# A change to a kernel

A Trainium2 kernel in Tile for eight cores. Each change is traced through the code before it is run; then its result is given, and at the end why.

## The inputs

From the reference program:

~~~python
kernel_name = 'mk_seq_postln_d1_jaxref_r8_7f47a7'
~~~

The reference program's inputs, by name, type and shape, before any split over the cores:

~~~text
L0_attn_x_BSE: bfloat16 [4, 1024, 128]
L0_attn_w_q: bfloat16 [128, 16, 64]
L0_attn_w_k: bfloat16 [128, 16, 64]
L0_attn_w_v: bfloat16 [128, 16, 64]
L0_attn_w_o: bfloat16 [128, 16, 64]
L0_ffn_W_exp: bfloat16 [128, 512]
L0_ffn_b_exp: bfloat16 [512]
L0_ffn_up_weights: bfloat16 [9, 256, 2, 2]
L0_ffn_up_bias: bfloat16 [512]
L0_ffn_down_weights: bfloat16 [9, 256, 2, 2]
L0_ffn_W_con: bfloat16 [512, 128]
L0_ffn_b_con: bfloat16 [128]
L0_ffn_down_bias: bfloat16 [128]
~~~

## The kernel

This version passes the check below.

~~~python
from contextlib import ExitStack
import concourse.bass as bass
from concourse import mybir
from concourse.libnrt import PhysicalAddress, get_dma_mask_from_physical, logical_to_physical_core_id
from concourse.masks import make_identity
BF = mybir.dt.bfloat16
F32 = mybir.dt.float32
I32 = mybir.dt.int32
ALU = mybir.AluOpType
ACT = mybir.ActivationFunctionType
AX = mybir.AxisListType
PSUM = bass.MemoryType.PSUM
EPS = 1e-5
EROOT = (0.03564453125, (128 * EPS) ** 0.5 - 0.03564453125)
RG = [list(range(8))]
def input_shard_spec():
    return {
        "L0_attn_x_BSE": (("core_a", "core_b"), None, None),
        "L0_attn_w_q": (None, "hbm", None),
        "L0_attn_w_k": (None, "hbm", None),
        "L0_attn_w_v": (None, "hbm", None),
        "L0_attn_w_o": (None, "hbm", None),
    }
def kernel(tc, ins, outs):
    nc = tc.nc
    out = outs[0]
    x = ins["L0_attn_x_BSE"]
    with ExitStack() as es:
        cst = es.enter_context(tc.tile_pool(name="cst", bufs=1))
        wrk = es.enter_context(tc.tile_pool(name="wrk", bufs=4))
        ptp = es.enter_context(tc.tile_pool(name="ptp", bufs=6))
        sps = es.enter_context(tc.tile_pool(name="sps", bufs=2, space=PSUM))
        ops = es.enter_context(tc.tile_pool(name="ops", bufs=2, space=PSUM))
        mps = es.enter_context(tc.tile_pool(name="mps", bufs=2, space=PSUM))
        def misc(name="misc", dt=F32):
            nmisc[0] += 1
            early = nmisc[0] <= 10 and nmisc[0] % 2 == 0
            return (ops if early else mps).tile([128, 512] if dt == F32 else [128, 1024], dt, name=name, tag="o" if early else "misc")
        nmisc = [0]
        ident = cst.tile([128, 128], BF, name="ident")
        make_identity(nc, ident[:])
        xk = cst.tile([128, 8, 128], BF, name="xk")
        wq = cst.tile([128, 512], BF, name="wq")
        wk = cst.tile([128, 512], BF, name="wk")
        wv = cst.tile([128, 512], BF, name="wv")
        wo = cst.tile([128, 512], BF, name="wo")
        def load_heads(eng, dst, key):
            eng.dma_start(out=dst[:], in_=ins[key][:, :, :].rearrange("e h k -> e (h k)"))
        nc.sync.dma_start(out=xk[:, 0:2, :], in_=x[0, 0:256, :].rearrange("(j p) d -> p j d", p=128))
        load_heads(nc.scalar, wk, "L0_attn_w_k")
        load_heads(nc.sync, wq, "L0_attn_w_q")
        load_heads(nc.scalar, wv, "L0_attn_w_v")
        nc.sync.dma_start(out=xk[:, 2:8, :], in_=x[0, 256:1024, :].rearrange("(j p) d -> p j d", p=128))
        load_heads(nc.sync, wo, "L0_attn_w_o")
        rank = nc.sync.partition_id()
        pid = nc.partition_id()
        par = pid % 2
        chunk = pid // 2
        other = chunk * 2 + (1 - par)
        nc.scalar.preload_act_table(ACT.Exp)
        wz = cst.tile([128, 128], BF, name="wz")
        nc.vector.memset(wz[:], 0.0)
        va = cst.tile([128, 8, 8, 65], BF, name="va")
        nc.gpsimd.memset(va[:, :, :, 64:65], 1.0)
        bw = [ins["L0_ffn_up_weights"], ins["L0_ffn_down_weights"]]
        wst = [cst.tile([128, 2, 2 ** s * 4], BF, name=f"wst{s}") for s in range(7)]
        for s in range(7):
            r = 2 ** s
            n = 64 // r
            for side in range(2):
                src = bw[side][s, bass.ds(chunk * 64, 64), :, :].rearrange("(n w) a b -> n (w a b)", w=r)
                nc.sync.dma_start(out=wst[s][:, side, :], in_=src.unsqueeze(1).to_broadcast([n, 2 * r, 4 * r]))
        w7 = cst.tile([128, 2, 2, 4], BF, name="w7")
        w8 = cst.tile([128, 2, 2, 4], BF, name="w8")
        for side in range(2):
            nc.sync.dma_start(out=w7[:, side, :, :], in_=bw[side][7, :, :, :].rearrange("(n p) a b -> p n (a b)", p=128))
            nc.sync.dma_start(out=w8[:, side, :, :], in_=bw[side][8, :, :, :].rearrange("(n p) a b -> p n (a b)", p=128))
        wexp = cst.tile([128, 128], BF, name="wexp")
        nc.sync.dma_start(out=wexp[:], in_=ins["L0_ffn_W_exp"][:, bass.ds(chunk * 128, 128)])
        wcon = cst.tile([128, 4, 128], BF, name="wcon")
        nc.sync.dma_start(out=wcon[:], in_=ins["L0_ffn_W_con"][:, :].rearrange("(c p) d -> p c d", p=128))
        bexp = cst.tile([128, 1], BF, name="bexp")
        upb = cst.tile([128, 4], BF, name="upb")
        brow = cst.tile([128, 129], BF, name="brow")
        nc.gpsimd.memset(brow[:], 0.0)
        nc.gpsimd.memset(brow[0:1, 128:129], EROOT[0])
        nc.gpsimd.memset(brow[32:33, 128:129], EROOT[1])
        with nc.allow_non_contiguous_dma(reason="small bias columns"):
            nc.sync.dma_start(out=bexp[:], in_=ins["L0_ffn_b_exp"][bass.ds(chunk * 128, 128)].rearrange("(p o) -> p o", o=1))
            nc.sync.dma_start(out=upb[:], in_=ins["L0_ffn_up_bias"][:].rearrange("(c p) -> p c", p=128))
        nc.sync.dma_start(out=brow[0:1, 0:128], in_=ins["L0_ffn_b_con"][:].rearrange("(o d) -> o d", o=1))
        nc.sync.dma_start(out=brow[1:2, 0:128], in_=ins["L0_ffn_down_bias"][:].rearrange("(o d) -> o d", o=1))
        cent = cst.tile([128, 128], BF, name="cent")
        nc.gpsimd.tensor_scalar(out=cent[:], in0=ident[:], scalar1=1.0, scalar2=-1.0 / 128, op0=ALU.mult, op1=ALU.add)
        hcent = cst.tile([128, 128], BF, name="hcent")
        nc.gpsimd.tensor_scalar(out=hcent[:], in0=ident[:], scalar1=0.5, scalar2=-1.0 / 256, op0=ALU.mult, op1=ALU.add)
        nhalf = cst.tile([128, 4], F32, name="nhalf")
        nc.gpsimd.memset(nhalf[:], -0.5)
        ones2 = cst.tile([128, 128], BF, name="ones2")
        nc.gpsimd.memset(ones2[:], 1.0)
        xT = cst.tile([128, 1024], BF, name="xT")
        qT = cst.tile([128, 4, 1024], BF, name="qT")
        kT = cst.tile([128, 4, 1024], BF, name="kT")
        def evac(eng, dst, src):
            if eng == "a":
                nc.scalar.copy(dst, src)
            else:
                nc.vector.tensor_copy(dst, src)
        def proj_x(t, eng):
            ps = misc("xtp", BF)
            for b in range(2):
                nc.tensor.transpose(ps[:, b * 128:(b + 1) * 128], xk[:, 2 * t + b, :], ident[:])
            evac(eng, xT[:, 256 * t:256 * t + 256], ps[:, 0:256])
        def proj_qk(t, w, dst, hp0, n, eng):
            ps = misc("qkp")
            for i in range(n):
                hp = hp0 + i
                nc.tensor.matmul(ps[:, i * 256:(i + 1) * 256], lhsT=w[:, hp * 128:(hp + 1) * 128], rhs=xT[:, 256 * t:256 * t + 256], start=True, stop=True)
            evac(eng, dst[:, hp0:hp0 + n, 256 * t:256 * t + 256], ps[:, 0:n * 256].rearrange("p (n q) -> p n q", n=n))
        def proj_v(j, eng):
            ps = misc("vp")
            nc.tensor.matmul(ps[:], lhsT=xT[:, j * 128:(j + 1) * 128], rhs=wv[:], start=True, stop=True)
            evac(eng, va[:, j, :, 0:64], ps[:].rearrange("p (h k) -> p h k", h=8))
        woT = cst.tile([128, 4, 128], BF, name="woT")
        def proj_wo():
            ps = misc("wop")
            for c in range(4):
                nc.tensor.matmul(ps[:, c * 128:(c + 1) * 128], lhsT=wo[:, c * 128:(c + 1) * 128], rhs=cent[:], start=True, stop=True)
            nc.vector.tensor_copy(woT[:].rearrange("p a b -> p (a b)"), ps[:])
        def projections(t):
            e = "v"
            return [
                lambda: proj_x(t, e),
                lambda: proj_qk(t, wq, qT, 0, 2, e),
                lambda: proj_qk(t, wk, kT, 0, 2, e),
                lambda: proj_v(2 * t, e),
                lambda: proj_v(2 * t + 1, e),
                lambda: proj_qk(t, wq, qT, 2, 2, e),
                lambda: proj_qk(t, wk, kT, 2, 2, e),
            ]
        class Unit:
            pass
        units = []
        for t in range(4):
            for hp in range(4):
                order = list(range(t))
                order.insert(0 if t == 1 and hp == 3 else min(t, 1), None)
                for k, jp in enumerate(order):
                    u = Unit()
                    u.t, u.hp, u.jp = t, hp, jp
                    u.diag = jp is None
                    u.first = k == 0
                    u.last = k == t
                    units.append(u)
        def s_mm(u):
            t, hp = u.t, u.hp
            ps = sps.tile([128, 2, 512], F32, name="s", tag="s")
            p = ptp.tile([128, 2, 512], BF, name="pt", tag="pt")
            def mm(dst, hh, j, q0, n):
                r0 = hh * 64
                nc.tensor.matmul(dst, lhsT=kT[r0:r0 + 64, hp, j * 128:(j + 1) * 128], rhs=qT[r0:r0 + 64, hp, q0:q0 + n], start=True, stop=True, skip_group_check=True)
            if u.diag:
                for hh in range(2):
                    mm(ps[:, hh, 0:256], hh, 2 * t, 256 * t, 256)
                for hh in range(2):
                    mm(ps[:, hh, 256:384], hh, 2 * t + 1, 256 * t + 128, 128)
                nc.scalar.activation(p[:, :, 0:384], ps[:, :, 0:384], ACT.Exp, scale=0.125)
                pm = p[:].rearrange("p h (b q) -> p h b q", q=128)[:, :, 0::2, :]
                nc.gpsimd.affine_select(out=pm, in_=pm, pattern=[[0, 2], [0, 2], [1, 128]], compare_op=ALU.is_ge, fill=0.0, base=0, channel_multiplier=-1)
            else:
                for b in range(2):
                    for hh in range(2):
                        mm(ps[:, hh, b * 256:(b + 1) * 256], hh, 2 * u.jp + b, 256 * t, 256)
                nc.scalar.activation(p[:], ps[:], ACT.Exp, scale=0.125)
            u.p = p
        rall = cst.tile([128, 4, 4, 2, 2], F32, name="rall")
        ot = [cst.tile([128, 4, 256], BF, name=f"ot{t}") for t in range(2)]
        obox = {}
        def av_mm(u):
            t, hp = u.t, u.hp
            if u.first:
                obox[(t, hp)] = ops.tile([128, 512], F32, name="o", tag="o")
            o = obox[(t, hp)][:, 0:260].rearrange("p (a b c) -> p a b c", a=2, b=2)
            blocks = []
            for hh in range(2):
                if u.diag:
                    blocks += [(0, hh, 2 * t, 0), (1, hh, 2 * t, 128), (1, hh, 2 * t + 1, 256)]
                else:
                    blocks += [(qt, hh, 2 * u.jp + b, b * 256 + qt * 128) for b in range(2) for qt in range(2)]
            for i, (qt, hh, j, c0) in enumerate(blocks):
                nc.tensor.matmul(o[:, qt, hh, :], lhsT=u.p[:, hh, c0:c0 + 128], rhs=va[:, j, 2 * hp + hh, :], start=(u.first and i == 0), stop=u.last, skip_group_check=True)
            if u.last:
                r = rall[:, t, hp, :, :]
                nc.vector.reciprocal(r, o[:, :, :, 64])
                on = wrk.tile([128, 2, 2, 64], BF, name="on", tag="on")
                nc.vector.tensor_tensor(out=on[:], in0=o[:, :, :, 0:64], in1=r.unsqueeze(3).to_broadcast([128, 2, 2, 64]), op=ALU.mult)
                u.on = on
        def o_transpose(*us):
            ps = misc("otp", BF)
            for i, u in enumerate(us):
                for qt in range(2):
                    nc.tensor.transpose(ps[:, i * 256 + qt * 128:i * 256 + (qt + 1) * 128], u.on[:, qt, :, :].rearrange("p h k -> p (h k)"), ident[:])
            t, hp, n = us[0].t, us[0].hp, len(us)
            nc.vector.tensor_copy(ot[t % 2][:, hp:hp + n, :].rearrange("p a b -> p (a b)"), ps[:, 0:n * 256])
        ysend = [cst.tile([128, 128], BF, name=f"ysend{t}") for t in range(4)]
        yrecv = [cst.tile([128, 8, 128], BF, name=f"yrecv{t}") for t in range(3)]
        ylast = cst.tile([128, 128], BF, name="ylast")
        fown = cst.tile([128, 2], BF, name="fown")
        nc.gpsimd.memset(fown[:], 0.0)
        flast = cst.tile([128, 8, 2], BF, name="flast")
        yown = [cst.tile([128, 128], F32, name=f"yown{t}") for t in range(4)]
        pre = [cst.tile([128, 129], F32, name=f"pre{t}") for t in range(4)]
        for t in range(4):
            nc.gpsimd.memset(pre[t][:, 128:129], (128 * EPS) ** 0.5)
        x1T = cst.tile([128, 512], BF, name="x1T")
        fsend = cst.tile([128, 512], BF, name="fsend")
        frecv = cst.tile([128, 8, 512], BF, name="frecv")
        fevery = cst.tile([128, 8, 512], BF, name="fevery")
        fcount = cst.tile([1, 1], I32, name="fcount")
        fm = cst.tile([128, 1], BF, name="fm")
        onec = cst.tile([128, 1], BF, name="onec")
        nc.gpsimd.memset(onec[:], 1.0)
        wsend = cst.tile([128, 260], BF, name="wsend")
        nc.gpsimd.memset(wsend[:], 0.0)
        wall = cst.tile([128, 8, 260], BF, name="wall")
        every = [cst.tile([128, 8, 128], BF, name=f"every{t}") for t in range(4)]
        for t in range(4):
            nc.vector.memset(every[t][:], 0.0)
        class Norm:
            def __init__(self, srcs):
                n = self.n = len(srcs)
                self.srcs = srcs
                self.st = wrk.tile([128, n, 6], F32, name="st", tag=f"st{n}")
                self.mv = wrk.tile([128, n, 2], F32, name="mv", tag=f"mv{n}")
                self.ve = wrk.tile([128, n], F32, name="ve", tag=f"ve{n}")
                self.rs = wrk.tile([128, n], F32, name="rs", tag=f"rs{n}")
            def stats(self, i):
                nc.vector.bn_stats(out=self.st[:, i, :], in_=self.srcs[i])
            def aggr(self, i):
                nc.vector.bn_aggr(out=self.mv[:, i, :], in_=self.st[:, i, :])
            def rstd(self):
                nc.vector.tensor_scalar_add(self.ve[:], self.mv[:, :, 1], EPS)
                nc.gpsimd.tensor_tensor(self.rs[:], self.ve[:], nhalf[:, 0:self.n], op=ALU.pow)
            def apply(self, i, dst):
                nc.vector.tensor_scalar(out=dst, in0=self.srcs[i], scalar1=self.mv[:, i, 0:1], scalar2=self.rs[:, i:i + 1], op0=ALU.subtract, op1=ALU.mult)
        class CNorm:
            def __init__(self, srcs):
                n = self.n = len(srcs)
                self.srcs = srcs
                self.sq = wrk.tile([128, n], F32, name="sq", tag=f"sq{n}")
                self.rs = wrk.tile([128, n], F32, name="rs", tag=f"rs{n}")
            def square(self, i, on_act):
                if on_act:
                    junk = wrk.tile([128, 129], BF, name="junk", tag="junka")
                    nc.scalar.activation(junk[:], self.srcs[i], ACT.Square, accum_out=self.sq[:, i:i + 1])
                else:
                    junk = wrk.tile([128, 129], BF, name="junk", tag="junkv")
                    nc.vector.scalar_tensor_tensor(out=junk[:], in0=self.srcs[i], scalar=1.0, in1=self.srcs[i], op0=ALU.mult, op1=ALU.mult, accum_out=self.sq[:, i:i + 1])
            def rstd(self):
                nc.gpsimd.tensor_tensor(self.rs[:], self.sq[:], nhalf[:, 0:self.n], op=ALU.pow)
            def apply(self, i, dst):
                nc.vector.tensor_scalar(out=dst, in0=self.srcs[i][:, 0:128], scalar1=self.rs[:, i:i + 1], scalar2=128 ** 0.5, op0=ALU.mult, op1=ALU.mult)
        def ln_stats(srcs):
            a = Norm(srcs)
            for i in range(a.n):
                a.stats(i)
            for i in range(a.n):
                a.aggr(i)
            a.rstd()
            return a
        def ln_apply(a, dsts):
            for i, d in enumerate(dsts):
                a.apply(i, d)
        with tc.collective(replica_groups=RG, shared_outs=[wall[:]] + [b[:] for b in yrecv[:3]] + [e[:] for e in every] + [frecv[:], fevery[:], ylast[:], flast[:]], sems=12) as cc:
            def bcast(dst, src, k):
                inc = cc.remote_dma_broadcast_einops(dst[:], src[:], remote_sem=cc.sems[k], repeat="R p f -> S p R f")
                cc.wait_inc(cc.sems[k], inc, acquire=[dst[:]])
            def route(arm, rank):
                phys = logical_to_physical_core_id(arm.logical - arm.logical % 8 + rank, arm.node_id_4)
                pa = PhysicalAddress.from_phys(phys, node_id=arm.node_id_4)
                return dict(pid=pa.pnc, routing_id=pa.rid, dma_engine_mask=get_dma_mask_from_physical(int(arm) % 128, phys))
            def arrivals(arm, ranks):
                me = int(arm) % 128
                base = arm.logical - arm.logical % 8
                return sum(get_dma_mask_from_physical(logical_to_physical_core_id(base + r, arm.node_id_4), me).bit_count() for r in ranks)
            def y_mm(y, t, hp):
                for qt in range(2):
                    yq = y[:, qt * 128:(qt + 1) * 128]
                    if hp is None:
                        lh = xT[:, 256 * t:256 * t + 256].rearrange("p (q two) -> p two q", two=2)[:, qt, :]
                        nc.tensor.matmul(yq, lhsT=lh, rhs=hcent[:], start=(qt == 0), stop=False, skip_group_check=True)
                    else:
                        lh = ot[t % 2][:, hp, :].rearrange("p (q two) -> p two q", two=2)[:, qt, :]
                        nc.tensor.matmul(yq, lhsT=lh, rhs=woT[:, hp, :], start=False, stop=(hp == 3), skip_group_check=True)
            def finish_t(t):
                y = misc("y")
                y_mm(y, t, None)
                for hp in range(4):
                    y_mm(y, t, hp)
                send_t(t, y)
                nc.vector.tensor_copy(yown[t][:], y[:, bass.ds(par * 128, 128)])
            def flags():
                rf = rall[:].rearrange("p t a b c -> p (t a b c)")
                g1 = wrk.tile([128, 64], F32, name="g1", tag="g1")
                g2 = wrk.tile([128, 64], F32, name="g2", tag="g2")
                nc.vector.tensor_scalar(out=g1[:], in0=rf, scalar1=1e-30, scalar2=None, op0=ALU.is_ge)
                nc.vector.scalar_tensor_tensor(out=g2[:], in0=rf, scalar=1e30, in1=g1[:], op0=ALU.is_le, op1=ALU.mult)
                nc.vector.tensor_reduce(out=fown[:, 0:1], in_=g2[:], axis=AX.X, op=ALU.min)
            def send_t(t, y):
                nc.vector.tensor_copy(ysend[t][:], y[:, bass.ds((1 - par) * 128, 128)])
                bcast(yrecv[t], ysend[t], t)
            def swap_last(y):
                nc.vector.tensor_copy(ysend[3][:], y[:, bass.ds((1 - par) * 128, 128)])
                nc.vector.tensor_copy(yown[3][:], y[:, bass.ds(par * 128, 128)])
                for arm in tc.SwitchCoreId([mybir.EngineType.Pool]):
                    peer = arm.logical % 8 ^ 1
                    cc.remote_dma(ylast[:], ysend[3][:], remote_sem=cc.sems[3], **route(arm, peer))
                    cc.wait_inc(cc.sems[3], arrivals(arm, [peer]), acquire=[ylast[:]])
                flags()
                bcast(flast, fown, 11)
            def recv_last():
                nc.vector.tensor_tensor(out=pre[3][:, 0:128], in0=yown[3][:], in1=ylast[:], op=ALU.add)
            def recv_t(t):
                nc.vector.tensor_tensor(out=pre[t][:, 0:128], in0=yown[t][:], in1=yrecv[t][:, bass.ds(other, 1), :].rearrange("p o d -> p (o d)"), op=ALU.add)
            def store(t, eng):
                ov = out[:, :, :].rearrange("b (t p two) d -> t p b (two d)", t=4, two=2)
                eng.dma_start(out=ov[t], in_=every[t][:].rearrange("p (b two) d -> p b (two d)", two=2))
            n1 = {}
            def norm1_stats():
                a = n1[0] = CNorm([pre[t][:] for t in range(3)])
                for t in range(3):
                    a.square(t, False)
                a.rstd()
            def count_flags():
                ps = misc("cnt")
                nc.tensor.matmul(ps[0:1, 0:1], lhsT=fm[:], rhs=onec[:], start=True, stop=True)
                nc.vector.tensor_copy(fcount[:], ps[0:1, 0:1])
            def exact_attention():
                qrow = cst.tile([128, 1], F32, name="qrow")
                krow = cst.tile([128, 1024], F32, name="krow")
                pen = cst.tile([128, 2, 1024], F32, name="pen")
                sf = cst.tile([128, 1024], F32, name="sf")
                pf = cst.tile([128, 1024], BF, name="pf")
                ptf = cst.tile([128, 8, 128], BF, name="ptf")
                qs = cst.tile([128, 256], BF, name="qs")
                ks = cst.tile([128, 1024], BF, name="ks")
                vs = cst.tile([128, 8, 2, 64], BF, name="vs")
                ws = cst.tile([128, 128], BF, name="ws")
                xs = cst.tile([128, 256], BF, name="xs")
                onf = cst.tile([128, 2, 64], BF, name="onf")
                otf = cst.tile([128, 128], BF, name="otf")
                yall = cst.tile([128, 4, 2, 128], F32, name="yall")
                sc = cst.tile([128, 4], F32, name="sc")
                ya = cst.tile([128, 4, 128], F32, name="ya")
                gf = cst.tile([128, 4, 512], BF, name="gf")
                gs = cst.tile([128, 5, 128], BF, name="gs")
                ofa = cst.tile([128, 512], BF, name="ofa")
                nc.gpsimd.iota(krow[:], pattern=[[1, 1024]], base=0, channel_multiplier=0, allow_small_or_imprecise_dtypes=True)
                nc.gpsimd.iota(qrow[:], pattern=[[0, 1]], base=0, channel_multiplier=2, allow_small_or_imprecise_dtypes=True)
                def rows(ap, qt):
                    return ap.rearrange("p (q two) -> p two q", two=2)[:, qt, :]
                for ti in range(4):
                    nc.vector.tensor_copy(xs[:], xT[:, bass.ds(ti * 256, 256)])
                    for qt in range(2):
                        y = misc("yf")
                        nc.tensor.matmul(y[:, 0:128], lhsT=rows(xs[:], qt), rhs=hcent[:], start=True, stop=True)
                        nc.vector.tensor_copy(yall[:, bass.ds(ti, 1), qt, :].rearrange("p o d -> p (o d)"), y[:, 0:128])
                        nc.vector.tensor_scalar(out=pen[:, qt, :], in0=krow[:], scalar1=qrow[:], scalar2=-3e38, op0=ALU.is_gt, op1=ALU.mult)
                        nc.vector.tensor_scalar(out=qrow[:], in0=qrow[:], scalar1=float(1 if qt == 0 else 255), scalar2=None, op0=ALU.add)
                    for hi in range(4):
                        nc.vector.tensor_copy(qs[:], qT[:, bass.ds(hi, 1), bass.ds(ti * 256, 256)].rearrange("p o q -> p (o q)"))
                        nc.vector.tensor_copy(ks[:], kT[:, bass.ds(hi, 1), :].rearrange("p o q -> p (o q)"))
                        nc.vector.tensor_copy(vs[:], va[:, :, bass.ds(hi * 2, 2), 0:64])
                        nc.vector.tensor_copy(ws[:], woT[:, bass.ds(hi, 1), :].rearrange("p o q -> p (o q)"))
                        for qt in range(2):
                            for hh in range(2):
                                r0 = hh * 64
                                ps = sps.tile([128, 2, 512], F32, name="s", tag="s")
                                for b in range(2):
                                    nc.tensor.matmul(ps[:, b, :], lhsT=rows(qs[r0:r0 + 64, :], qt), rhs=ks[r0:r0 + 64, b * 512:(b + 1) * 512], start=True, stop=True)
                                nc.vector.tensor_tensor(out=sf[:], in0=ps[:].rearrange("p a b -> p (a b)"), in1=pen[:, qt, :], op=ALU.add)
                                nc.vector.tensor_reduce(out=sc[:, 0:1], in_=sf[:], axis=AX.X, op=ALU.max)
                                nc.vector.tensor_scalar(out=sc[:, 1:2], in0=sc[:, 0:1], scalar1=-0.125, scalar2=None, op0=ALU.mult)
                                nc.scalar.activation(pf[:], sf[:], ACT.Exp, scale=0.125, bias=sc[:, 1:2], accum_out=sc[:, 2:3])
                                nc.vector.reciprocal(sc[:, 3:4], sc[:, 2:3])
                                pp = misc("ptp", BF)
                                for j in range(8):
                                    nc.tensor.transpose(pp[:, j * 128:(j + 1) * 128], pf[:, j * 128:(j + 1) * 128], ident[:])
                                nc.vector.tensor_copy(ptf[:].rearrange("p j q -> p (j q)"), pp[:])
                                po = misc("po")
                                for j in range(8):
                                    nc.tensor.matmul(po[:, 0:64], lhsT=ptf[:, j, :], rhs=vs[:, j, hh, :], start=(j == 0), stop=(j == 7))
                                nc.vector.tensor_scalar(out=onf[:, hh, :], in0=po[:, 0:64], scalar1=sc[:, 3:4], scalar2=None, op0=ALU.mult)
                            pt = misc("otf", BF)
                            nc.tensor.transpose(pt[:, 0:128], onf[:].rearrange("p h k -> p (h k)"), ident[:])
                            nc.vector.tensor_copy(otf[:], pt[:, 0:128])
                            y = misc("yf")
                            nc.tensor.matmul(y[:, 0:128], lhsT=otf[:], rhs=ws[:], start=True, stop=True)
                            yd = yall[:, bass.ds(ti, 1), qt, :].rearrange("p o d -> p (o d)")
                            nc.vector.tensor_tensor(out=yd, in0=y[:, 0:128], in1=yd, op=ALU.add)
                nc.vector.tensor_copy(fsend[:].rearrange("p (t d) -> p t d", t=4), yall[:, :, bass.ds(1 - par, 1), :].rearrange("p t o d -> p t (o d)"))
                bcast(frecv, fsend, 9)
                nc.vector.tensor_tensor(
                    out=ya[:],
                    in0=yall[:, :, bass.ds(par, 1), :].rearrange("p t o d -> p t (o d)"),
                    in1=frecv[:, bass.ds(other, 1), :].rearrange("p o (t d) -> p t (o d)", t=4),
                    op=ALU.add,
                )
                for ti in range(4):
                    src = ya[:, bass.ds(ti, 1), :].rearrange("p o d -> p (o d)")
                    x1b = wrk.tile([128, 128], BF, name="x1b", tag="x1b")
                    ln_apply(ln_stats([src]), [x1b[:]])
                    ps = misc("x1p", BF)
                    nc.tensor.transpose(ps[:, 0:128], x1b[:], ident[:])
                    nc.vector.tensor_copy(x1T[:, bass.ds(ti * 128, 128)], ps[:, 0:128])
                for b in range(4):
                    ps = misc("fup")
                    nc.tensor.matmul(ps[:], lhsT=wup[:, b * 128:(b + 1) * 128], rhs=x1T[:], start=True, stop=True)
                    nc.scalar.activation(gf[:, b, :], ps[:], ACT.Gelu, bias=bup[:, b:b + 1])
                for ti in range(4):
                    nc.vector.tensor_copy(gs[:, 0:4, :], gf[:, :, bass.ds(ti * 128, 128)])
                    nc.vector.tensor_copy(gs[:, 4, :], x1T[:, bass.ds(ti * 128, 128)])
                    z = misc("zf")[:, 0:128]
                    nc.tensor.matmul(z, lhsT=ones2[:], rhs=brow[:, 0:128], start=True, stop=False)
                    nc.tensor.matmul(z, lhsT=gs[:, 4, :], rhs=cent[:], start=False, stop=False)
                    for b in range(4):
                        nc.tensor.matmul(z, lhsT=gs[:, b, :], rhs=wall[:, 2 * b, 130:258], start=False, stop=(b == 3))
                    ln_apply(ln_stats([z]), [ofa[:, bass.ds(ti * 128, 128)]])
                bcast(fevery, ofa, 10)
                for t in range(4):
                    nc.vector.tensor_copy(every[t][:], fevery[:, :, t * 128:(t + 1) * 128])
                    store(t, nc.gpsimd)
            def norm1_apply(a):
                x1 = wrk.tile([128, a.n, 128], BF, name="x1b", tag=f"x1b{a.n}")
                for i in range(a.n):
                    a.apply(i, x1[:, i, :])
                a.x1 = x1
            def norm1_tr(a, t):
                ps = misc("x1p", BF)
                for i in range(a.n):
                    nc.tensor.transpose(ps[:, i * 128:(i + 1) * 128], a.x1[:, i, :], ident[:])
                nc.vector.tensor_copy(x1T[:, t * 128:(t + a.n) * 128], ps[:, 0:a.n * 128])
            kk = cst.tile([128, 2, 2, 2, 2, 2], F32, name="kk")
            prep = {}
            def ffn_prep_pool():
                eng = nc.gpsimd
                m1 = cst.tile([128, 7], F32, name="m1")
                m0 = cst.tile([128, 7], F32, name="m0")
                idx = cst.tile([128, 7], I32, name="idx")
                bit = cst.tile([128, 7], I32, name="bit")
                eng.iota(idx[:], pattern=[[0, 7]], base=0, channel_multiplier=1)
                for s in range(7):
                    eng.memset(bit[:, s:s + 1], 2 ** s)
                nc.vector.tensor_tensor(out=bit[:], in0=idx[:], in1=bit[:], op=ALU.bitwise_and)
                nc.vector.tensor_scalar(out=m1[:], in0=bit[:], scalar1=1, scalar2=None, op0=ALU.is_ge)
                nc.vector.tensor_scalar(out=m0[:], in0=bit[:], scalar1=1, scalar2=None, op0=ALU.is_lt)
                yield
                tcur = None
                for s in range(7):
                    r = 2 ** s
                    w4 = wst[s][:].rearrange("p a (w o i) -> p a o w i", o=2, i=2)
                    sel = cst.tile([128, 2, 2, r], F32, name=f"sel{s}")
                    sel1 = cst.tile([128, 2, 2, r], F32, name=f"selb{s}")
                    eng.tensor_tensor(sel[:], w4[:, :, :, :, 0], m0[:, s:s + 1].unsqueeze(2).unsqueeze(3).to_broadcast([128, 2, 2, r]), op=ALU.mult)
                    if s > 4:
                        yield
                    eng.tensor_tensor(sel1[:], w4[:, :, :, :, 1], m1[:, s:s + 1].unsqueeze(2).unsqueeze(3).to_broadcast([128, 2, 2, r]), op=ALU.mult)
                    if s > 2:
                        yield
                    eng.tensor_tensor(sel[:], sel[:], sel1[:], op=ALU.add)
                    if s > 5:
                        yield
                    if tcur is None:
                        tcur = sel[:].rearrange("p a o w -> p a (o w)")
                    else:
                        tn = cst.tile([128, 2, 2, r], BF if s == 6 else F32, name=f"tn{s}")
                        for o in range(2):
                            eng.tensor_tensor(tn[:, :, o, :], tcur, sel[:, :, o, :], op=ALU.mult)
                        tcur = tn[:].rearrange("p a o w -> p a (o w)")
                    yield
                prep["M"] = tcur
            wet = cst.tile([128, 129], BF, name="wet")
            kc = cst.tile([128, 4], F32, name="kc")
            xa = cst.tile([128, 128], F32, name="xa")
            xb = cst.tile([128, 128], BF, name="xb")
            xc = cst.tile([128, 128], F32, name="xc")
            mT = cst.tile([128, 128], BF, name="mT")
            wmean = cst.tile([128, 1], F32, name="wmean")
            bmean = cst.tile([128, 1], F32, name="bmean")
            def center_bias():
                nc.vector.tensor_reduce(out=bmean[:], in_=brow[:, 0:128], axis=AX.X, op=ALU.add)
                nc.vector.tensor_scalar(out=bmean[:], in0=bmean[:], scalar1=1.0 / 128, scalar2=None, op0=ALU.mult)
                nc.vector.tensor_scalar(out=brow[:, 0:128], in0=brow[:, 0:128], scalar1=bmean[:], scalar2=None, op0=ALU.subtract)
            def ffn_kk():
                for side in range(2):
                    for o8 in range(2):
                        a7 = w7[:, side, :, :].rearrange("p i8 (o7 i7) -> p o7 i8 i7", o7=2)
                        a8 = w8[:, side, :, o8 * 2:o8 * 2 + 2].unsqueeze(3).to_broadcast([128, 2, 2, 2])
                        nc.gpsimd.tensor_tensor(kk[:, side, o8, :, :, :], a7, a8, op=ALU.mult)
                kv = kk[:].rearrange("p a b c d e -> p a (b c) (d e)")
                nc.gpsimd.tensor_copy(kc[:].unsqueeze(2), kv[:, 1, :, bass.ds(chunk, 1)])
            def ffn_wet():
                ps = misc("wet", BF)
                nc.tensor.transpose(ps[:, 0:128], wexp[:], ident[:])
                nc.vector.tensor_copy(wet[:, 0:128], ps[:, 0:128])
                nc.vector.tensor_copy(wet[:, 128:129], bexp[:])
            def ffn_x(co):
                if co == 0:
                    nc.gpsimd.tensor_tensor(xa[:], wcon[:, 0, :], kc[:, 0:1].to_broadcast([128, 128]), op=ALU.mult)
                else:
                    dst = xb if co == 3 else xa
                    nc.gpsimd.tensor_tensor(xc[:], wcon[:, co, :], kc[:, co:co + 1].to_broadcast([128, 128]), op=ALU.mult)
                    nc.gpsimd.tensor_tensor(dst[:], xa[:], xc[:], op=ALU.add)
            def ffn_mT():
                ps = misc("mTp", BF)
                nc.tensor.transpose(ps[:, 0:128], prep["M"][:, 1, :], ident[:])
                nc.vector.tensor_copy(mT[:], ps[:, 0:128])
            def ffn_prep_send():
                ps = misc("yp")
                nc.tensor.matmul(ps[:, 0:129], lhsT=prep["M"][:, 0, :], rhs=wet[:], start=True, stop=True, skip_group_check=True)
                nc.tensor.matmul(ps[:, 130:258], lhsT=mT[:], rhs=xb[:], start=True, stop=True, skip_group_check=True)
                nc.vector.tensor_copy(wsend[:, 0:129], ps[:, 0:129])
                nc.vector.tensor_reduce(out=wmean[:], in_=ps[:, 130:258], axis=AX.X, op=ALU.add)
                nc.vector.tensor_scalar(out=wmean[:], in0=wmean[:], scalar1=1.0 / 128, scalar2=None, op0=ALU.mult)
                nc.vector.tensor_scalar(out=wsend[:, 130:258], in0=ps[:, 130:258], scalar1=wmean[:], scalar2=None, op0=ALU.subtract)
                bcast(wall, wsend, 4)
            wup = cst.tile([128, 512], BF, name="wup")
            bup = cst.tile([128, 4], F32, name="bup")
            bupb = cst.tile([128, 4], BF, name="bupb")
            dg = cst.tile([128, 16, 128], BF, name="dg")
            def ffn_prep_dg(co):
                kv = kk[:].rearrange("p a b c d e -> p a (b c) (d e)")
                for ci in range(4):
                    nc.vector.tensor_scalar(out=dg[:, co * 4 + ci, :], in0=ident[:], scalar1=kv[:, 0, co, ci:ci + 1], scalar2=None, op0=ALU.mult)
            def ffn_prep_all():
                kv = kk[:].rearrange("p a b c d e -> p a (b c) (d e)")
                wpair = wall[:].rearrange("p (c two) f -> p c two f", two=2)[:, :, 0, :]
                ps = misc("wupp")
                for co in range(4):
                    for ci in range(4):
                        nc.tensor.matmul(ps[:, co * 128:(co + 1) * 128], lhsT=wall[:, 2 * ci, 0:128], rhs=dg[:, co * 4 + ci, :], start=(ci == 0), stop=(ci == 3))
                nc.vector.tensor_copy(wup[:], ps[:])
                tb = cst.tile([128, 4, 4], F32, name="tb")
                nc.vector.tensor_tensor(out=tb[:], in0=kv[:, 0, :, :], in1=wpair[:, :, 128].unsqueeze(1).to_broadcast([128, 4, 4]), op=ALU.mult)
                tb2 = cst.tile([128, 4], F32, name="tb2")
                nc.vector.reduce_sum(out=tb2[:], in_=tb[:], axis=AX.X)
                nc.vector.tensor_tensor(out=bup[:], in0=tb2[:], in1=upb[:], op=ALU.add)
                nc.vector.tensor_copy(bupb[:], bup[:])
            def up_bias(b0, n, ps):
                w = bupb[:, b0:b0 + n].unsqueeze(2).to_broadcast([128, n, ps.shape[-1] // n])
                nc.tensor.matmul(ps, lhsT=ident[:], rhs=w, start=True, stop=False, skip_group_check=True)
            def up(b, ps, x1, first):
                nc.tensor.matmul(ps, lhsT=wup[:, b * 128:(b + 1) * 128], rhs=x1, start=first, stop=True, skip_group_check=True)
            def down(z, g, t):
                nc.tensor.matmul(z, lhsT=ones2[:], rhs=brow[:], start=True, stop=False, skip_group_check=True)
                z = z[:, 0:128]
                nc.tensor.matmul(z, lhsT=x1T[:, t * 128:(t + 1) * 128], rhs=cent[:], start=False, stop=False, skip_group_check=True)
                for b in range(4):
                    nc.tensor.matmul(z, lhsT=g[:, b * 128:(b + 1) * 128], rhs=wall[:, 2 * b, 130:258], start=False, stop=(b == 3), skip_group_check=True)
            def ship(ts):
                for arm in tc.SwitchCoreId([mybir.EngineType.Pool]):
                    r = arm.logical % 8
                    for t in ts:
                        if r:
                            cc.remote_dma(every[t][:, r, :], every[t][:, 0, :], remote_sem=cc.sems[5 + t], **route(arm, 0))
                        else:
                            cc.wait_inc(cc.sems[5 + t], arrivals(arm, range(1, 8)), acquire=[every[t][:, 1:8, :]])
            events = {}
            def later(step, *fs):
                events.setdefault(step, []).extend(fs)
            def warm(n):
                for _ in range(n):
                    nc.tensor.matmul(wps[:, 0, 0:128], lhsT=wz[:], rhs=wz[:], start=True, stop=True, skip_group_check=True)
            LAG = 3
            ENG = {mybir.EngineType.PE, mybir.EngineType.Activation, mybir.EngineType.DVE, mybir.EngineType.Pool}
            with tc.manual_schedule(engines=ENG):
                gen = ffn_prep_pool()
                done = []
                wps = sps.tile([128, 2, 512], F32, name="s", tag="s")
                A, V = "a", "v"
                warm(14)
                proj_x(0, V)
                warm(4)
                proj_qk(0, wk, kT, 0, 1, V)
                proj_qk(0, wq, qT, 0, 1, A)
                proj_qk(0, wq, qT, 1, 1, A)
                proj_qk(0, wk, kT, 1, 1, V)
                later(0, lambda: proj_qk(0, wq, qT, 2, 2, A), lambda: proj_qk(0, wk, kT, 2, 2, V))
                later(1, lambda: proj_x(1, V), lambda: proj_v(0, V))
                later(2, lambda: proj_v(1, A))
                later(3, lambda: proj_qk(1, wq, qT, 0, 2, A), lambda: proj_qk(1, wk, kT, 0, 2, V))
                later(4, lambda: proj_v(2, V))
                later(5, lambda: proj_v(3, A))
                later(6, lambda: proj_qk(1, wq, qT, 2, 2, V))
                later(7, lambda: proj_qk(1, wk, kT, 2, 2, A))
                later(8, lambda: proj_x(2, V))
                later(9, lambda: proj_qk(2, wq, qT, 0, 2, A))
                later(10, lambda: proj_qk(2, wk, kT, 0, 2, V))
                later(11, proj_wo)
                later(12, lambda: proj_v(4, A))
                later(13, lambda: proj_v(5, V))
                later(14, lambda: finish_t(0))
                later(15, lambda: proj_qk(2, wq, qT, 2, 2, V))
                later(16, lambda: proj_qk(2, wk, kT, 2, 2, V))
                later(19, lambda: proj_x(3, V))
                later(20, lambda: proj_qk(3, wq, qT, 0, 2, V))
                later(21, lambda: finish_t(1))
                later(22, lambda: proj_qk(3, wk, kT, 0, 2, V))
                later(24, lambda: proj_v(6, V))
                later(26, lambda: proj_v(7, V))
                later(28, lambda: proj_qk(3, wq, qT, 2, 2, V))
                later(29, lambda: proj_qk(3, wk, kT, 2, 2, V))
                later(30, lambda: finish_t(2))
                later(34, lambda: [recv_t(t) for t in range(3)], norm1_stats)
                later(36, lambda: norm1_apply(n1[0]))
                later(39, lambda: norm1_tr(n1[0], 0))
                for k in range(24):
                    later(k, lambda: next(gen, None))
                later(16, ffn_kk)
                later(23, ffn_wet)
                for co in range(4):
                    later(19 + co, lambda co=co: ffn_x(co))
                later(25, ffn_mT)
                later(27, ffn_prep_send)
                for co in range(4):
                    later(30 + co, lambda co=co: ffn_prep_dg(co))
                later(33, center_bias)
                later(34, ffn_prep_all)
                for i in range(len(units)):
                    s_mm(units[i])
                    if i >= LAG:
                        av_mm(units[i - LAG])
                    for f in events.pop(i, []):
                        f()
                    if i >= LAG + 2 and units[i - LAG - 2].last:
                        done.append(units[i - LAG - 2])
                        if done[-1].t == 3 or len(done) == 2:
                            o_transpose(*done)
                            done.clear()
                assert not events, sorted(events)
                gt = [cst.tile([128, 512], BF, name=f"gt{t}") for t in range(4)]
                n = len(units)
                def up_t(t, ps):
                    for b in range(4):
                        up(b, ps[:, b * 128:(b + 1) * 128], x1T[:, t * 128:(t + 1) * 128], False)
                def gelu(g, ps):
                    nc.scalar.activation(g, ps, ACT.Gelu)
                av_mm(units[n - 3])
                o_transpose(units[n - 5])
                av_mm(units[n - 2])
                nc.scalar.preload_act_table(ACT.Gelu)
                y = misc("y")
                y_mm(y, 3, None)
                for hp in range(2):
                    y_mm(y, 3, hp)
                s1 = sps.tile([128, 2, 512], F32, name="s", tag="s")
                av_mm(units[n - 1])
                s2 = sps.tile([128, 2, 512], F32, name="s", tag="s")
                y_mm(y, 3, 2)
                up_bias(0, 4, s1[:, 0, :])
                up_t(0, s1[:, 0, :])
                gelu(gt[0][:], s1[:, 0, :])
                o_transpose(units[n - 1])
                up_bias(0, 4, s2[:, 0, :])
                y_mm(y, 3, 3)
                swap_last(y)
                up_t(1, s2[:, 0, :])
                gelu(gt[1][:], s2[:, 0, :])
                up_bias(0, 4, s1[:, 1, :])
                up_t(2, s1[:, 1, :])
                gelu(gt[2][:], s1[:, 1, :])
                zs = []
                for t in range(2):
                    zs.append(ops.tile([128, 512], F32, name="z", tag="o")[:, 0:129])
                    down(zs[t], gt[t], t)
                zs.append(misc("z")[:, 0:129])
                down(zs[2], gt[2], 2)
                a2 = CNorm(zs[0:2])
                a2.square(0, True)
                a2.square(1, True)
                a22 = CNorm(zs[2:3])
                a22.square(0, True)
                recv_last()
                a1 = CNorm([pre[3][:]])
                a1.square(0, False)
                a1.rstd()
                a2.rstd()
                a22.rstd()
                s3 = sps.tile([128, 2, 512], F32, name="s", tag="s")
                for h in range(2):
                    up_bias(2 * h, 2, s3[:, h, 0:256])
                wps = sps.tile([128, 2, 512], F32, name="s", tag="s")
                warm(10)
                norm1_apply(a1)
                norm1_tr(a1, 3)
                for b in range(4):
                    up(b, s3[:, b // 2, b % 2 * 128:(b % 2 + 1) * 128], x1T[:, 384:512], False)
                for h in range(2):
                    gelu(gt[3][:, h * 256:(h + 1) * 256], s3[:, h, 0:256])
                for t in range(2):
                    a2.apply(t, every[t][:, 0, :])
                a22.apply(0, every[2][:, 0, :])
                ship(range(3))
                nc.vector.tensor_reduce(out=fm[:], in_=flast[:, :, 0], axis=AX.X, op=ALU.min)
                z3 = ops.tile([128, 512], F32, name="z", tag="o")
                down(z3[:, 0:129], gt[3], 3)
                count_flags()
                a3 = CNorm([z3[:, 0:129]])
                a3.square(0, True)
                a3.rstd()
                a3.apply(0, every[3][:, 0, :])
                ship([3])
            with tc.If(rank == 0):
                for t in range(4):
                    store(t, nc.sync)
            okv = nc.values_load(fcount[0:1, 0:1], engines=ENG, min_val=0, max_val=128)
            with tc.If(okv < 128, preferred_fallthrough_block=False):
                exact_attention()
~~~

## The check

Each version is built for the chip and then run in the instruction-level simulator with its race detector on. The run must end, and the outputs must be finite and agree with the reference within bounds. A version can fail by a data race, a semaphore race, a deadlock, NaN or inf, wrong values, a read of memory that it has not written, or a refusal by the build. The simulator fills memory that was never written with NaN and refuses most reads of bytes that still belong to an earlier tile. Tile gives a tile its slot at its first write; tiles of one tag take their slots in the order in which the code first writes them, while other ready work may be reordered; a deadlock over slots is found when the kernel is built. The race detector takes semaphore waits and drains, with what follows from them, as order. Queue order serves between TensorE's matmuls and transposes, except in the row-tile case below; on another engine it does not order a compute instruction's write after an earlier compute instruction's read, whatever the distance. It also counts as data races, when nothing orders them, two engines on one PSUM bank and 32-partition quadrant, reads included; two matmuls from different row tiles of one tiling mode into one bank and quadrant; and two Pool instructions in which different Q7 cores both read or both write the same 16 partitions, the cores being counted from each operand's start partition. A wait on an engine's compute instruction covers its earlier compute instructions. Most reads of SBUF or PSUM bytes last written under another tensor's name are refused, padding included.

## Change 1, to the kernel above

~~~diff
--- before.py
+++ after.py
@@ -195,13 +195,11 @@
                 on = wrk.tile([128, 2, 2, 64], BF, name="on", tag="on")
                 nc.vector.tensor_tensor(out=on[:], in0=o[:, :, :, 0:64], in1=r.unsqueeze(3).to_broadcast([128, 2, 2, 64]), op=ALU.mult)
                 u.on = on
-        def o_transpose(*us):
-            ps = misc("otp", BF)
-            for i, u in enumerate(us):
-                for qt in range(2):
-                    nc.tensor.transpose(ps[:, i * 256 + qt * 128:i * 256 + (qt + 1) * 128], u.on[:, qt, :, :].rearrange("p h k -> p (h k)"), ident[:])
-            t, hp, n = us[0].t, us[0].hp, len(us)
-            nc.vector.tensor_copy(ot[t % 2][:, hp:hp + n, :].rearrange("p a b -> p (a b)"), ps[:, 0:n * 256])
+        def o_transpose(u):
+            ps = obox[(u.t, u.hp)][:, 260:388].bitcast(BF)
+            for qt in range(2):
+                nc.tensor.transpose(ps[:, qt * 128:(qt + 1) * 128], u.on[:, qt, :, :].rearrange("p h k -> p (h k)"), ident[:])
+            nc.vector.tensor_copy(ot[u.t % 2][:, u.hp, :], ps)
         ysend = [cst.tile([128, 128], BF, name=f"ysend{t}") for t in range(4)]
         yrecv = [cst.tile([128, 8, 128], BF, name=f"yrecv{t}") for t in range(3)]
         ylast = cst.tile([128, 128], BF, name="ylast")
@@ -575,7 +573,6 @@
             ENG = {mybir.EngineType.PE, mybir.EngineType.Activation, mybir.EngineType.DVE, mybir.EngineType.Pool}
             with tc.manual_schedule(engines=ENG):
                 gen = ffn_prep_pool()
-                done = []
                 wps = sps.tile([128, 2, 512], F32, name="s", tag="s")
                 A, V = "a", "v"
                 warm(14)
@@ -627,16 +624,17 @@
                 later(33, center_bias)
                 later(34, ffn_prep_all)
                 for i in range(len(units)):
-                    s_mm(units[i])
+                    if not 4 <= i < 24:
+                        s_mm(units[i])
+                    elif i % 2 == 0:
+                        s_mm(units[i])
+                        s_mm(units[i + 1])
                     if i >= LAG:
                         av_mm(units[i - LAG])
                     for f in events.pop(i, []):
                         f()
                     if i >= LAG + 2 and units[i - LAG - 2].last:
-                        done.append(units[i - LAG - 2])
-                        if done[-1].t == 3 or len(done) == 2:
-                            o_transpose(*done)
-                            done.clear()
+                        o_transpose(units[i - LAG - 2])
                 assert not events, sorted(events)
                 gt = [cst.tile([128, 512], BF, name=f"gt{t}") for t in range(4)]
                 n = len(units)
~~~

### Trace

1. The diff, hunk by hunk.
 - `o_transpose` takes one unit. It no longer calls `misc("otp", BF)` (pool `mps`, tag "misc"). Its target is `obox[(u.t, u.hp)][:, 260:388].bitcast(BF)`: the upper part of the unit's own accumulator bank (pool `ops`, tag "o", `bufs=2`). The copy writes `ot[u.t % 2][:, u.hp, :]`.
 - `done = []` goes.
 - The loop issues `s_mm` in pairs for 4 <= i < 24 (tags "s" and "pt").
 - `o_transpose(units[i - LAG - 2])` is called for every last unit, without pairing.

2. Shapes and bytes. Columns 260 to 387 in fp32 are 128 words, so 256 bf16 after the bitcast, at byte 1040 of a 2048-byte bank. Each transpose writes 128 bf16, an even count at unit step on a 4-byte boundary. The PSUM page of the Trainium skill says such pairs land at their own addresses. The destination `ot[..][:, u.hp, :]` is [128, 256], equal to `ps`. Operands are legal: PE writes PSUM, and VectorE reads PSUM bf16 at an aligned address.

3. Does the transpose damage the accumulator? The same page says that it clears the bank's bits, not its data. The transpose reads `u.on`, which the `tensor_tensor` over `o[:, :, :, 0:64]` writes after the reciprocal. So both VectorE reads of the bank, and all matmuls of the group (`u.last`), precede it through a true dependency. No collision and no lost sum. The copy reads only columns the two transposes wrote, under the same tile. This closes.

4. Pairing of `s_mm`. Units: t=0 is 0..3, t=1 is 4..11, t=2 is 12..23, t=3 is 24..39. Step 4 issues units 4 and 5 (hp 0 of t=1), which need `proj_qk(1, ...)`, first half, of step 3: present. Step 8 issues 8 and 9 (hp 2), which need the second half from steps 6 and 7: present. Step 12 issues 12 and 13, which need steps 9 and 10. Step 18 issues 18 and 19 (hp 2 of t=2), which need steps 15 and 16. Step 22 issues 22 and 23, and step 24 unit 24 alone, with q and k of t=3 from steps 20 and 22. All are written earlier.

5. Slots of the pairing. At step 4, "pt" holds units 1..5 before `av_mm(units[1])`, five of six. Generally at even i the live ones are i-3..i+1, five. "s" has two slots and each is freed by its own Exp on ScalarE, which needs nothing later on PE. Closed.

6. Slot use of tag "o". `misc` puts calls 2, 4, 6, 8 and 10 there. Counting: `proj_x(0)` is 1, the four `proj_qk` are 2..5, step 0 is 6 and 7, step 1 is 8 and 9, step 2 is 10. Each is released by its evacuation copy, and none is left after step 2. The removed "otp" calls start at step 6 or later, beyond call 10, so the parity is unchanged.

7. Now the lifetime of the accumulators. Before, the last access to an `o` tile was the VectorE multiply in `av_mm`. Now it is the `nc.vector.tensor_copy(ot[...], ps)` in `o_transpose`, two steps after `av_mm` of the last unit. For t=0 every unit is both first and last (`order` is `[None]`), so each takes a new tile.

8. The first trips by hand.
 - Step 3: `av_mm(units[0])` first writes tile (0,0). One slot.
 - Step 4: `av_mm(units[1])` first writes tile (0,1). Both slots held.
 - Step 5: `av_mm(units[2])` makes and first writes tile (0,2). Only later in the same trip does `if i >= LAG + 2 and units[0].last` call `o_transpose(units[0])`.
 So the third tile needs a slot while (0,0) still awaits its transposes and copy, and (0,1) awaits its own at step 6.

9. Can the transposes of unit 0 go ahead of the matmuls of unit 2? Both are on PE. The whole loop stands in `with tc.manual_schedule(engines=ENG)`, and ENG contains PE, so the PE stream is laid out by hand in written order. The tail fits that: `z3` of tag "o" is first written only after `a2.apply` has read `zs[0]` and `zs[1]`. With written order kept, unit 2's matmul waits for the release of (0,0), and that release waits for a transpose behind the matmul on the same queue. The page on TensorE states that matmuls stay in program order, and a transpose is a matmul. That is a cycle. Only a scheduler free to hoist the transposes would escape it.

10. Other phases. t=1: hp 0 is first written at step 7 and transposed at step 10; hp 2 is first written at step 11, so two slots serve. At step 6 the same cycle would return: tile (0,3) at `av_mm(units[3])` before `o_transpose(units[1])`. At t=3 unit 36 is first written at step 39, after unit 31's transposes at step 36. The tail's `o_transpose(units[n - 1])` precedes the `z` tiles. So only t=0 packs one tile per step.

11. `ot` buffers: t=0 is transposed at steps 5..8 and used by `finish_t(0)` at 14; t=2 writes `ot[0]` from step 19. t=1 is transposed at 10, 12, 14 and 16, and `finish_t(1)` comes at 21. Order holds.

12. Weighing. Numbers, banks and the pairing close. The longer life of the accumulator leaves three tiles wanted from two slots at step 5, with the releasing transposes behind the waiting matmul on PE. This is met when the kernel is built, on the written order, before anything runs. The forecast is a deadlock over the slots of tag "o".

Verdict before the run: it deadlocks (chance of passing: 8 in 100).

### Result

The version deadlocked.

~~~text
concourse.bass_interp.DeadlockException: Deadlock detected!
Tile o_429 (needed by I-430, InstMatmult from kernel.py::191) is waiting for a slot of tag 'o' (without tag= or offset=, a tile's tag is its name) of pool 'ops' (bufs=2); all of that tag's slots are held by o_371, o_412.
If the tiles on a line above must be live at the same time, raise bufs= for their tag or give some of them another tag.
Core 0, ins I-431, InstMatmult from kernel.py::191 deadlocked waiting for instruction I-430, InstMatmult from kernel.py::191 to start in instruction I-431
Core 0, ins I-432, InstMatmult from kernel.py::191 deadlocked waiting for instruction I-431, InstMatmult from kernel.py::191 to start in instruction I-432
Core 0, ins I-435, InstMatmult from kernel.py::191 deadlocked waiting for instruction I-433, InstMatmult from kernels/tile_own_3
~~~

## Trying a fix

Steps 8 and 9 found it: I-430 at line 191 is the first write of o_429, unit 2's accumulator, while o_371 and o_412, those of units 0 and 1, hold both slots of tag 'o'. The transposes releasing o_371 stand behind that matmul in PE order.

~~~diff
--- before.py
+++ after.py
@@ -630,10 +630,10 @@
                         s_mm(units[i])
                         s_mm(units[i + 1])
+                    if i >= LAG + 2 and units[i - LAG - 2].last:
+                        o_transpose(units[i - LAG - 2])
                     if i >= LAG:
                         av_mm(units[i - LAG])
                     for f in events.pop(i, []):
                         f()
-                    if i >= LAG + 2 and units[i - LAG - 2].last:
-                        o_transpose(units[i - LAG - 2])
                 assert not events, sorted(events)
                 gt = [cst.tile([128, 512], BF, name=f"gt{t}") for t in range(4)]
~~~

At step 5 unit 0's transposes and copy now precede unit 2's first matmul; steps 6 and 7 release units 1 and 2 for units 3 and 4 likewise. Later phases first write one accumulator in two or more steps, so two slots serve. Each transpose reads an `on` issued two trips earlier, so no new cycle appears. PSUM space is unchanged. The remaining risk is a fault in the shared bank or the paired `s_mm` calls that the deadlock hid. Chance of passing: 85 in 100.

The patched version passed the check.

The run confirms that transposing before `av_mm` removes the slot cycle, with own-bank transposes and `s_mm` pairs kept; the patched version was not run on a chip. The patch cures the fault. It gives up the step's events, and `av_mm`, as work between `av_mm(units[i - LAG - 2])` and its unit's transposes. The move is needed only for units 0 to 2, so a reorder limited to them is another place to mend. No run tested the pairing alone.

## Why change 1 failed

The rule is that a tile's slot is free only after its last use. With `bufs=2`, a third first write on PE must therefore not stand before the transposes that release the first tile. It follows from the slot count and the order fixed by `tc.manual_schedule(engines=ENG)`. Before the change, the multiply in `av_mm` ended the accumulator's life and the transposes went to tag "misc", so nothing later on PE held the slot.

On a chip. The build stops while the instructions are being ordered, so no program exists and nothing reaches a chip.

The trace in hindsight. The decision came in step 8, with step 9 giving the written PE order; the message confirms both. In step 10, "At step 6 the same cycle would return" is right in order, but the build stops at the third tile, so that is not run. Its t=1 figures hold, but "so two slots serve" and "So only t=0 packs one tile per step" overlook the first write of t=1: at step 7, one step after tile (0,3), `av_mm(units[4])` stands before `o_transpose(units[2])`, while (0,2) and (0,3) still hold both slots, so the same cycle would return there too. Step 9 left open whether the scheduler could hoist the transposes; the result settles that it did not. The patched version keeps the own-bank transposes for every t and the paired `s_mm`, so steps 2 to 5 are supported by its pass in the simulator.

To carry over. When a change moves a late result into an existing tile, recount how many tiles of that tag are live at the densest first writes, across the boundary between phases too, and check whether the releasing instruction stands behind the waiting one in the written order.
